# A change to a kernel

A Trainium2 kernel in raw Bass. Each change is traced through the code before it is run; then its result is given, and at the end why.

## The inputs

From the reference program:

~~~python
kernel_name = 'mk_sandwich_d1_jaxref_r8_140a74'
~~~

The reference program's inputs, by name, type and shape:

~~~text
L0_attn_x: float32 [2, 1024, 128]
L0_attn_wq: float32 [128, 1024]
L0_attn_wk_down: float32 [128, 64]
L0_attn_wv_down: float32 [128, 64]
L0_attn_wk_up: float32 [32, 128]
L0_attn_wv_up: float32 [32, 128]
L0_attn_wo: float32 [1024, 128]
L0_ffn_gate_weight: float32 [32, 128]
L0_ffn_gate_bias: float32 [32]
L0_ffn_w_gate: float32 [32, 128, 64]
L0_ffn_w_up: float32 [32, 128, 64]
L0_ffn_w_down: float32 [32, 64, 128]
L0_ffn_shared_w_gate: float32 [128, 64]
L0_ffn_shared_w_up: float32 [128, 64]
L0_ffn_shared_w_down: float32 [64, 128]
L0_ffn_anchor_w_gate: float32 [16, 128, 32]
L0_ffn_anchor_w_up: float32 [16, 128, 32]
L0_ffn_anchor_w_down: float32 [16, 32, 128]
~~~

## The kernel

This version passes the check below. Parts that the changes do not touch are left out, as marked.

~~~python
from contextlib import ExitStack
import concourse.bass as bass
from concourse import mybir
ACT = mybir.ActivationFunctionType
ALU = mybir.AluOpType
AX = mybir.AxisListType
F32 = mybir.dt.float32
F32R = mybir.dt.float32r
BF16 = mybir.dt.bfloat16
U32 = mybir.dt.uint32
P = 128
B, T, D = 2, 1024, 128
HEADS, GROUPS, HD, LAT = 8, 2, 128, 32
REP = HEADS // GROUPS
CH = 512
TPC = CH // P
CPB = T // CH
NCH = B * CPB
NT = B * T // P
SCALE = HD ** -0.5
EPS = 1e-5
QROWS = 3 * LAT
KROWS = QROWS + 3
MASK = -1e30
E, EI = 32, 64
L, LI = 16, 32
SI = 64
EG, ETOP, GTOP = 4, 6, 2
EPG = E // EG
ET, LT = E * EI // P, L * LI // P
MT = ET + LT + 1
WROWS = 3 * E + L
ROUTED_SCALE, ANCHOR_ALPHA = 0.2, 0.1
BIG = 3.0e38
SENTINEL = 3.2e38
BLOCKS = [(b, c, g) for b in range(B) for c in range(CPB) for g in range(GROUPS)]
NB = len(BLOCKS)
SLOTS = 3
KTBUF = 3
EXP_LAG = 1
PV_LAG = 2
QRING = 3
MISC_KINDS = ("xT", "kproj", "vproj", "proj", "shift", "rb", "post_out", "post_T", "post_logits", "post_cwT", "fin_T")
ROUTE_STEPS = 6
QUIET = ("load", "wsplit", "post_add", "fin_add")
TAKES = {"xn_mom": {"ln"}, "post_out": {"ln", "misc"}, "fin_T": {"ln", "misc"}}
GIVES = {"xT": {"ln"}, "post_nrm": {"misc"}, "post_T": {"ln"}, "fin_nrm": {"misc"}, "fin_add": {"ln"}}
def make_timeline():
    line = []
    slots = 0
    held = set()
    agenda = []
    def put(ev):
        line.append(ev)
        held.update(TAKES.get(ev[0], ()))
        held.difference_update(GIVES.get(ev[0], ()))
    def chain(*steps):
        agenda.append([slots + steps[0][0], list(steps)])
    def may(ev):
        needs = set(TAKES.get(ev[0], ()))
        if ev[0] in MISC_KINDS:
            needs.add("misc")
        return not needs & held
    def tick(limit=1):
        for c in list(agenda):
            while c[1] and c[0] <= slots and may(c[1][0][1]):
                ev = c[1][0][1]
                loud = ev[0] not in QUIET
                if loud and limit == 0:
                    break
                limit -= loud
                put(ev)
                c[1].pop(0)
                if c[1]:
                    c[0] = slots + c[1][0][0]
            if not c[1]:
                agenda.remove(c)
    def slot(ev):
        nonlocal slots
        put(ev)
        slots += 1
        if ev[0] == "p1":
            exps.append([slots + EXP_LAG, ev[1:]])
        while exps and exps[0][0] <= slots:
            put(("exp", *exps.pop(0)[1]))
        if ev[0] == "p2" and ev[3] == 1:
            n, kt = ev[1:3]
            steps = [(0, ("pv", n, kt))]
            if kt == block_kts(n) - 1:
                steps.append((2, ("yl", n)))
                if BLOCKS[n][2] == GROUPS - 1:
                    steps += post(n // GROUPS)
            pvs.append([slots + PV_LAG, steps])
        if pvs and pvs[0][0] <= slots:
            steps = pvs.pop(0)[1]
            put(steps[0][1])
            if steps[1:]:
                agenda.insert(0, [slots + steps[1][0], steps[1:]])
        tick()
    def post(m):
        return ([(1, ("post_out", m)), (2, ("post_mom", m)), (2, ("post_nrm", m)), (0, ("post_add", m)), (3, ("post_mom2", m)),
                 (2, ("post_nrm2", m)), (2, ("post_T", m)), (3, ("post_logits", m)), (2, ("route", m, 0))]
                + [(1, ("route", m, r)) for r in range(1, ROUTE_STEPS)] + [(2, ("post_cwT", m))])
    def tokens(c):
        return [(1, ("xn_mom", c)), (2, ("xn_nrm", c)), (2, ("xT", c)), (2, ("kproj", c)), (2, ("vproj", c))]
    pvs = []
    exps = []
    def p1(n):
        width = 1 if BLOCKS[n][1] else 2
        return [("p1", n, i, j, width) for i in range(TPC) for j in range(0, REP, width)]
    for ev in [("xn_mom", 0), ("xn_nrm", 0), ("xT", 0), ("setup_T",), ("kproj", 0), ("setup_am",), ("proj", 0), ("vproj", 0), ("load", 0)]:
        put(ev)
    chain((2, ("proj", 1)))
    chain(*tokens(1))
    for ev in p1(0):
        slot(ev)
    while exps:
        put(("exp", *exps.pop(0)[1]))
    chain((0, ("split", 0)), (1, ("shift", 0)), (1, ("rs", 0)), (1, ("rb", 0)))
    while any(c[1][0][1][0] in ("split", "shift", "rs", "rb") for c in agenda):
        slots += 1
        tick(2)
    for n in range(NB):
        a = [("p2", n, kt, p) for kt in range(block_kts(n)) for p in range(2)]
        b = p1(n + 1) if n + 1 < NB else []
        if n + 2 < NB:
            chain((1, ("proj", n + 2)))
        if n < 2:
            chain(*tokens(n + 2))
        if n in (2, 4):
            which = n // 2 - 1
            chain(*[(2, ("wsplit", which, t)) for t in range(0, MT, 3)], *([(0, ("load", 1))] if which == 0 else []))
        tail = 4 if len(a) == 8 else 6
        lead = len(a) - tail
        done = 0
        for x, ev in enumerate(a):
            want = len(b) if x >= lead else -(-len(b) * (x + 1) // lead)
            while done < want:
                slot(b[done])
                done += 1
                if done == len(b):
                    agenda.insert(0, [slots + 1, [(0, ("split", n + 1)), (1, ("shift", n + 1)), (1, ("rs", n + 1)), (2, ("rb", n + 1))]])
            slot(ev)
    while pvs:
        slots += 1
        steps = pvs.pop(0)[1]
        put(steps[0][1])
        if steps[1:]:
            agenda.insert(0, [slots + steps[1][0], steps[1:]])
    while any(c[1][0][1][0] == "yl" for c in agenda):
        slots += 1
        tick()
    for k in range(NCH * MT + 2):
        if k < NCH * MT:
            put(("gu", k // MT, k % MT))
        if k >= 2:
            m, t = divmod(k - 2, MT)
            put(("down", m, t))
            if t == MT - 1:
                put(("fin_copy", m))
                chain((2, ("fin_T", m)), (3, ("fin_mom", m)), (2, ("fin_nrm", m)), (0, ("fin_add", m)))
        slots += 2
        tick()
    while agenda:
        slots += 1
        tick()
    return line
def block_kts(n):
    return TPC * (BLOCKS[n][1] + 1)
TIMELINE = make_timeline()
SLOT_ORDER = [e for e in TIMELINE if e[0] in ("p1", "p2")]
SLOT = {ev: u for u, ev in enumerate(SLOT_ORDER)}
EXP = {("p1" if ev[0] == "exp" else "p2", *ev[1:]): k for k, ev in enumerate(e for e in TIMELINE if e[0] in ("exp", "p2"))}
P1_LAST = {ev[1]: ev for ev in SLOT_ORDER if ev[0] == "p1"}
MISC = {ev: k for k, ev in enumerate(e for e in TIMELINE if e[0] in MISC_KINDS)}
P1 = {ev: k for k, ev in enumerate(e for e in TIMELINE if e[0] == "p1")}
KT = {ev: k for k, ev in enumerate(e for e in TIMELINE if e[0] == "pv")}
LN = {ev: k for k, ev in enumerate(e for e in TIMELINE if e[0] in ("xn_mom", "post_mom", "post_mom2", "fin_mom"))}
WSPLITS = range(0, MT, 3)
def build(nc, x, wq, wk_down, wv_down, wk_up, wv_up, wo, gate_weight, gate_bias, w_gate, w_up, w_down,
          shared_w_gate, shared_w_up, shared_w_down, anchor_w_gate, anchor_w_up, anchor_w_down, out):
    with ExitStack() as ctx:
        def sb(name, shape, dt=F32):
            return ctx.enter_context(nc.sbuf_tensor(name, shape, dt))
        def sem(name):
            return ctx.enter_context(nc.semaphore(name))
        x_sb = sb("x_sb", [P, NT, D])
        xT_hi = sb("xT_hi", [P, NT * P], F32R)
        xT_lo = sb("xT_lo", [P, NT * P], F32R)
        kst = sb("kst", [P, GROUPS, B * T], F32R)
        qst = sb("qst", [P, QRING, REP, CH], F32R)
        v_sb = sb("v_sb", [P, NT, GROUPS * LAT])
        q_hi = sb("q_hi", [P, CH], F32R)
        q_lo = sb("q_lo", [P, CH], F32R)
        k_hi = sb("k_hi", [GROUPS * LAT, CH], F32R)
        k_lo = sb("k_lo", [GROUPS * LAT, CH], F32R)
        probs = sb("probs", [P, KTBUF, REP, CH])
        ylat = sb("ylat", [P, GROUPS, CH])
        raw = sb("raw", [P, 3 * HEADS * HD])
        w_hi = sb("w_hi", [P, 2, MT, P], F32R)
        w_lo = sb("w_lo", [P, 2, MT, P], F32R)
# ... lines 202 to 206 left out
        smallT = sb("smallT", [P, 3 * E])
        a_s = sb("a_s", [P, HEADS * LAT])
        a_hi = sb("a_hi", [P, HEADS * LAT], F32R)
        a_lo = sb("a_lo", [P, HEADS * LAT], F32R)
        m_sb = sb("m_sb", [P, GROUPS, D])
        gwT_hi = sb("gwT_hi", [P, E], F32R)
        gwT_lo = sb("gwT_lo", [P, E], F32R)
# ... lines 214 to 224 left out
        rsum = sb("rsum", [P, TPC, REP])
        rsum_w = sb("rsum_w", [P, TPC, REP, LAT])
        nm_rest = sb("nm_rest", [P, 2, TPC, REP])
        nm3 = sb("nm3", [P, TPC, 3, REP], BF16)
        shift_rows = sb("shift_rows", [3 * REP, 2, CH], F32R)
        rb = sb("rb", [P, 2, CH])
        stats = sb("stats", [P, TPC, 6])
        mv = sb("mv", [P, TPC, 2])
# ... lines 233 to 254 left out
        cwT = sb("cwT", [WROWS, NCH, CH], BF16)
        moe = probs[:].rearrange("p a j n -> p (a j) n")
        oT = moe[:, 6, :]
        y_out = ylat[:].rearrange("p r (t d) -> p r t d", d=D)
# ... lines 259 to 262 left out
        ps = ctx.enter_context(nc.psum_tensor("ps", [P, 6, CH], F32))
        acc = ctx.enter_context(nc.psum_tensor("acc", [P, CH], F32))
        misc = ctx.enter_context(nc.psum_tensor("misc", [P, CH], F32))
        misc_bf = misc[:].bitcast(BF16)
        def slot(u):
            return ps[:, 2 * (u % SLOTS):2 * (u % SLOTS) + 2, :]
# ... lines 269 to 299 left out
        pv_done = sem("pv_done")
# ... lines 301 to 315 left out
        HILO = {ev: k for k, ev in enumerate(e for e in TIMELINE if e[0] in ("xT", "kproj", "proj", "post_T"))}
# ... lines 317 to 320 left out
        def _(sp):
            def load_inner(experts, anchors, shared):
                sp.dma_start(w_raw[:, 0:ET, :].rearrange("p t (e i) -> p (t e) i", i=EI), experts.rearrange("e d i -> d e i")).then_inc(gu_w_in, 16)
                sp.dma_start(w_raw[:, ET:ET + LT, :].rearrange("p t (e i) -> p (t e) i", i=LI), anchors.rearrange("e d i -> d e i")).then_inc(gu_w_in, 16)
                for r in range(2):
                    sp.dma_start(w_raw[:, MT - 1, SI * r:SI * r + SI], shared).then_inc(gu_w_in, 16)
            for c in range(NCH):
                if c == 1:
                    sp.dma_start(wkv[:, 0:GROUPS * LAT], wk_down).then_inc(kv_w_in, 16)
                    sp.dma_start(wkv[:, GROUPS * LAT:], wv_down).then_inc(kv_w_in, 16)
                    sp.dma_start(small[:, 0, :], wk_up).then_inc(up_w_in, 16)
                    sp.dma_start(small[:, 1, :], wv_up).then_inc(up_w_in, 16)
# ... lines 333 to 340 left out
            for ev in TIMELINE:
# ... lines 342 to 345 left out
                elif ev == ("load", 1):
                    sp.wait_ge(split_done, len(WSPLITS))
                    load_inner(w_up, anchor_w_up, shared_w_up)
                elif kind == "kproj":
                    c = ev[1]
                    sp.wait_ge(lo_ready, HILO[ev] + 1)
                    for g in range(GROUPS):
                        rows = slice(LAT * g, LAT * g + LAT)
                        for r, part in enumerate((k_hi, k_lo, k_hi)):
                            sp.dma_start(kst[LAT * r:LAT * r + LAT, g, CH * c:CH * c + CH].bitcast(F32), part[rows, :].bitcast(F32)).then_inc(k_in[c], 16)
                elif kind == "proj":
                    n = ev[1]
                    sp.wait_ge(lo_ready, HILO[ev] + 1)
                    if n >= QRING:
                        last = n - QRING
                        sp.wait_ge(slot_full, SLOT["p2", last, block_kts(last) - 1, 1] + 1)
                    for r, part in enumerate((q_hi, q_hi, q_lo)):
                        for j in range(REP):
                            sp.dma_start(qst[LAT * r:LAT * r + LAT, n % QRING, j, :].bitcast(F32), part[LAT * j:LAT * j + LAT, :].bitcast(F32)).then_inc(q_in[n % QRING], 16)
                elif kind == "shift":
                    n = ev[1]
# ... lines 367 to 376 left out
        def _(pool):
            links = [0]
            def link(ins):
                links[0] += 1
                ins.then_inc(pool_link, 1)
                pool.wait_ge(pool_link, links[0])
# ... lines 383 to 386 left out
            def rstd_of(ev):
                pool.wait_ge(var_ready, LN[ev] + 1)
                link(nc.gpsimd.tensor_scalar(var_eps[:], mv[:, :, 1], EPS, None, ALU.add))
                nc.gpsimd.tensor_tensor(rstd[:], var_eps[:], half[:].to_broadcast([P, TPC]), ALU.pow).then_inc(rstd_ready, 1)
# ... lines 391 to 413 left out
            nc.gpsimd.iota(anchor_lo[:], pattern=[[E // L, L]], base=0, channel_multiplier=0,
                           allow_small_or_imprecise_dtypes=True).then_inc(consts, 1)
            link(nc.gpsimd.memset(lower[:], 0.0))
            nc.gpsimd.affine_select(out=lower[:], in_=lower[:], compare_op=ALU.is_ge, fill=1.0, base=0,
# ... lines 418 to 420 left out
            nc.gpsimd.tensor_scalar(wd[:, ET:ET + LT, :], wd[:, ET:ET + LT, :], ANCHOR_ALPHA, None, ALU.mult).then_inc(anchors_scaled, 1)
            for ev in TIMELINE:
                kind = ev[0]
                if ev in LN and ev not in (("xn_mom", 0), ("xn_mom", 1)):
                    rstd_of(ev)
                elif kind == "post_add":
# ... lines 427 to 436 left out
                elif kind == "wsplit":
                    _, a, t = ev
                    if t == 0:
                        pool.wait_ge(gu_w_in, 16 * 4 * (a + 1))
                    ts = slice(t, min(MT, t + 3))
                    link(nc.gpsimd.tensor_copy(w_hi[:, a, ts, :], w_raw[:, ts, :]))
                    nc.gpsimd.tensor_tensor(w_lo[:, a, ts, :], w_raw[:, ts, :], w_hi[:, a, ts, :].bitcast(F32), ALU.subtract).then_inc(split_done, 1)
        CONSTS = 10
        @block.scalar
        def _(act):
            def evacuate_hi(ev, dst, src):
                act.wait_ge(misc_full, MISC[ev] + 1)
                nc.scalar.activation(dst, src, ACT.Copy).then_inc(hi_ready, 1)
            for ev in TIMELINE:
                kind = ev[0]
                if kind == "setup_T":
                    act.wait_ge(wT_full, 2)
                    nc.scalar.activation(wqT, ps[:, 0:2, :].rearrange("p a (h d) -> p (a h) d", d=D), ACT.Copy).then_inc(wqT_ready, 1)
                elif kind in ("xT", "post_T"):
                    c = ev[1]
                    evacuate_hi(ev, xT_hi[:, CH * c:CH * c + CH], misc[:])
                elif kind == "kproj":
                    c = ev[1]
                    if c >= 1:
                        act.wait_ge(k_in[c - 1], 16 * 3 * GROUPS)
                    evacuate_hi(ev, k_hi[:], misc[0:GROUPS * LAT, :])
                elif kind == "proj":
                    n = ev[1]
                    if n >= 1:
                        act.wait_ge(q_in[(n - 1) % QRING], 16 * 3 * REP * ((n - 1) // QRING + 1))
                    evacuate_hi(ev, q_hi[:], misc[:])
                elif kind == "exp":
                    _, n, i, j, width = ev
                    p1 = ("p1", *ev[1:])
                    keys = CH * BLOCKS[n][1] + P * (i + 1)
                    act.wait_ge(nmax_ready, P1[p1] + 1)
                    for r in range(width):
                        scores = slot(SLOT[p1]).rearrange("p a n -> p (a n)")[:, CH * r:CH * r + keys]
                        last = nc.scalar.activation(scores, scores, ACT.Exp, bias=nmax[:, n % 2, i, j + r:j + r + 1],
                                                    accum_out=sums[:, n % 2, i, j + r:j + r + 1])
                    last.then_inc(slot_free, 1)
                elif kind == "p2":
                    _, n, kt, p = ev
                    u = SLOT[ev]
                    off = P * max(0, kt - TPC * BLOCKS[n][1])
                    k = KT["pv", n, kt]
                    act.wait_ge(slot_full, u + 1)
                    if k >= KTBUF:
                        act.wait_ge(pv_done, k - KTBUF + 1)
                    nc.scalar.activation(probs[:, k % KTBUF, 2 * p:2 * p + 2, off:CH], slot(u)[:, :, 0:CH - off], ACT.Exp).then_inc(slot_free, 1)
                elif kind == "post_logits":
                    act.wait_ge(misc_full, MISC[ev] + 1)
                    nc.scalar.activation(enx[:].rearrange("p t e -> p (t e)"), misc[:, 0:TPC * E], ACT.Exp, scale=-1.0).then_inc(logits_read, 1)
                elif kind == "gu":
                    _, m, t = ev
                    k = MT * m + t
                    rows = SI if t == MT - 1 else P
                    act.wait_ge(gu_full, k + 1)
                    if k == 0:
                        act.wait_ge(pv_done, len(KT))
                    nc.scalar.activation(moe[0:rows, k % 2, :], ps[0:rows, 3 * (k % 2), :], ACT.Silu).then_inc(silu_ready, 1)
                elif kind == "fin_copy":
                    m = ev[1]
                    act.wait_ge(down_done, MT * (m + 1))
                    if m >= 1:
                        act.wait_ge(misc_full, MISC["fin_T", m - 1] + 1)
                    nc.scalar.activation(oT, acc[:], ACT.Copy).then_inc(oT_ready, 1)
        @block.vector
        def _(dve):
            links = [0]
            def link(ins):
                links[0] += 1
                ins.then_inc(vec_link, 1)
                dve.wait_ge(vec_link, links[0])
            def moments(src):
                for t in range(TPC):
                    last = nc.vector.bn_stats(stats[:, t, :], src[:, t, :])
                link(last)
                for t in range(TPC):
                    last = nc.vector.bn_aggr(mv[:, t, :], stats[:, t, :])
                last.then_inc(var_ready, 1)
            def normalise(ev, mom, src):
                k = NORMED[ev]
                dve.wait_ge(rstd_ready, LN[mom] + 1)
                if k:
# ... lines 522 to 526 left out
                    elif before == "post_nrm2":
                        dve.wait_ge(misc_full, MISC["post_T", m] + 1)
                    else:
                        dve.wait_ge(y_ready, m + 1)
                for t in range(TPC):
# ... lines 532 to 534 left out
            def evacuate_lo(ev, dst, src, hi):
                dve.wait_ge(misc_full, MISC[ev] + 1)
                dve.wait_ge(hi_ready, HILO[ev] + 1)
                nc.vector.tensor_tensor(dst, src, hi.bitcast(F32), ALU.subtract).then_inc(lo_ready, 1)
            def halves(dst_hi, dst_lo, src):
                link(nc.vector.tensor_copy(dst_hi, src))
                return nc.vector.tensor_tensor(dst_lo, src, dst_hi.bitcast(F32), ALU.subtract)
            for ev in TIMELINE:
# ... lines 543 to 556 left out
                elif kind == "setup_am":
                    dve.wait_ge(small_ready, 1)
                    link(halves(gwT_hi[:], gwT_lo[:], smallT[:, 2 * E:3 * E]))
                    dve.wait_ge(am_full, 1)
                    link(nc.vector.tensor_scalar(a_s[:], ps[:, 3, 0:HEADS * LAT], SCALE, None, ALU.mult))
                    link(halves(a_hi[:], a_lo[:], a_s[:]))
                    dve.wait_ge(am_full, 2)
                    nc.vector.tensor_copy(m_sb[:].rearrange("p g d -> p (g d)"), ps[:, 4, 0:GROUPS * D]).then_inc(setup_done, 1)
                elif kind == "xT":
                    c = ev[1]
                    evacuate_lo(ev, xT_lo[:, CH * c:CH * c + CH], misc[:], xT_hi[:, CH * c:CH * c + CH])
                elif kind == "kproj":
                    c = ev[1]
                    evacuate_lo(ev, k_lo[:], misc[0:GROUPS * LAT, :], k_hi[:])
                elif kind == "proj":
                    n = ev[1]
                    evacuate_lo(ev, q_lo[:], misc[:], q_hi[:])
                elif kind == "vproj":
                    c = ev[1]
                    dve.wait_ge(misc_full, MISC[ev] + 1)
                    nc.vector.tensor_copy(v_sb[:, TPC * c:TPC * c + TPC, :].rearrange("p t l -> p (t l)"),
                                          misc[:, 0:TPC * GROUPS * LAT]).then_inc(misc_free, 1)
                elif kind == "p1":
                    _, n, i, j, width = ev
                    u = SLOT[ev]
                    keys = CH * BLOCKS[n][1] + P * (i + 1)
                    dve.wait_ge(slot_full, u + 1)
                    if width == 1:
                        scores = slot(u).rearrange("p a n -> p (a n)")[:, 0:keys]
                    else:
                        scores = slot(u)[:, :, 0:keys]
                    nc.vector.tensor_reduce(nmax[:, n % 2, i, j:j + width], scores, AX.X, ALU.max, negate=True).then_inc(nmax_ready, 1)
                elif kind == "split":
                    n = ev[1]
                    dve.wait_ge(nmax_ready, P1[P1_LAST[n]] + 1)
                    if n >= 1:
                        dve.wait_ge(misc_full, MISC["shift", n - 1] + 1)
                    left = nmax[:, n % 2]
                    for part in range(3):
# ... lines 596 to 600 left out
                        link(nc.vector.tensor_tensor(nm_rest[:, part], left, nm3[:, :, part, :], ALU.subtract))
                        left = nm_rest[:, part]
                elif kind == "shift":
                    n = ev[1]
                    dve.wait_ge(misc_full, MISC[ev] + 1)
                    if n >= 2:
                        dve.wait_ge(shift_in[(n - 2) % QRING], 48 * ((n - 2) // QRING + 1))
                    nc.vector.tensor_copy(shift_rows[:, n % 2, :], misc[0:3 * REP, :]).then_inc(shift_ready, 1)
                elif kind == "rs":
                    n = ev[1]
                    dve.wait_ge(slot_free, EXP[P1_LAST[n]] + 1)
                    link(nc.vector.reciprocal(rsum[:], sums[:, n % 2]))
                    if n >= 1:
                        dve.wait_ge(misc_full, MISC["rb", n - 1] + 1)
                    nc.vector.tensor_copy(rsum_w[:], rsum[:].unsqueeze(3).to_broadcast([P, TPC, REP, LAT])).then_inc(rsum_ready, 1)
                elif kind == "rb":
                    n = ev[1]
                    dve.wait_ge(misc_full, MISC[ev] + 1)
                    if n >= 2:
                        dve.wait_ge(ylat_ready, n - 1)
                    nc.vector.tensor_copy(rb[:, n % 2, :], misc[:]).then_inc(misc_free, 1)
                elif kind == "yl":
                    n = ev[1]
                    b, c, g = BLOCKS[n]
                    dve.wait_ge(pv_done, KT["pv", n, block_kts(n) - 1] + 1)
                    dve.wait_ge(misc_free, FREED["rb", n] + 1)
                    if n >= GROUPS:
                        dve.wait_ge(misc_full, MISC["post_out", n // GROUPS - 1] + 1)
                    nc.vector.tensor_tensor(ylat[:, g, :], acc[:], rb[:, n % 2, :], ALU.mult).then_inc(ylat_ready, 1)
                elif kind == "post_mom":
                    m = ev[1]
                    dve.wait_ge(misc_full, MISC["post_out", m] + 1)
                    moments(misc[:].rearrange("p (t d) -> p t d", d=D))
                elif kind == "post_nrm":
                    m = ev[1]
                    normalise(ev, ("post_mom", m), misc[:].rearrange("p (t d) -> p t d", d=D))
                elif kind == "post_mom2":
                    m = ev[1]
                    dve.wait_ge(resid_ready, m + 1)
                    moments(x_sb[:, TPC * m:TPC * m + TPC, :])
                elif kind == "post_nrm2":
                    m = ev[1]
                    normalise(ev, ("post_mom2", m), x_sb[:, TPC * m:TPC * m + TPC, :])
                elif kind == "post_T":
                    m = ev[1]
                    evacuate_lo(ev, xT_lo[:, CH * m:CH * m + CH], misc[:], xT_hi[:, CH * m:CH * m + CH])
                elif kind == "route":
                    _, m, step = ev
                    if step == 0:
# ... lines 650 to 711 left out
                elif kind == "gu":
                    _, m, t = ev
                    k = MT * m + t
                    rows = SI if t == MT - 1 else P
                    bank = 3 * (k % 2)
                    dve.wait_ge(silu_ready, k + 1)
                    if k >= 2:
                        dve.wait_ge(down_done, k - 1)
                    if t == MT - 1:
                        nc.vector.tensor_tensor(moe[0:rows, 4 + k % 2, :], moe[0:rows, k % 2, :], ps[0:rows, bank + 1, :], ALU.mult).then_inc(h_ready, 1)
                    else:
                        link(nc.vector.tensor_tensor(moe[:, 2 + k % 2, :], moe[:, k % 2, :], ps[:, bank + 1, :], ALU.mult))
                        nc.vector.tensor_tensor(moe[:, 4 + k % 2, :], moe[:, 2 + k % 2, :], ps[:, bank + 2, :], ALU.mult).then_inc(h_ready, 1)
# ... lines 725 to 728 left out
                elif kind == "fin_nrm":
                    m = ev[1]
                    normalise(ev, ("fin_mom", m), misc[:].rearrange("p (t d) -> p t d", d=D))
        @block.tensor
        def _(pe):
            def misc_turn(ev):
# ... lines 735 to 746 left out
                elif before[0] in ("post_out", "fin_T"):
                    pe.wait_ge(normed_ready, NORMED[before[0].replace("out", "nrm").replace("T", "nrm"), before[1]] + 1)
                else:
                    pe.wait_ge(misc_free, FREED[before] + 1)
            def three(dst, lhs, rhs):
                nc.tensor.matmul(dst, lhs[0], rhs[0], start=True, stop=False)
                nc.tensor.matmul(dst, lhs[0], rhs[1], start=False, stop=False)
                return nc.tensor.matmul(dst, lhs[1], rhs[0], start=False, stop=True)
            for ev in TIMELINE:
                kind = ev[0]
                if kind == "setup_T":
                    pe.wait_ge(up_w_in, 16 * 3)
                    for r in range(3):
                        last = nc.tensor.transpose(ps[:, 2, E * r:E * r + E], small[:, r, :], ident[0:E, 0:E])
                    last.then_inc(wT_full, 1)
                    pe.wait_ge(attn_w_in, 16 * 2)
                    for h in range(HEADS):
                        last = nc.tensor.transpose(ps[:, h // 4, D * (h % 4):D * (h % 4) + D], wq_sb[:, HD * h:HD * h + HD], ident[:])
                    last.then_inc(wT_full, 1)
                elif kind == "setup_am":
                    pe.wait_ge(wqT_ready, 1)
                    pe.wait_ge(small_ready, 1)
                    for h in range(HEADS):
                        last = nc.tensor.matmul(ps[:, 3, LAT * h:LAT * h + LAT], wqT[:, h, :], smallT[:, 0:LAT], start=True, stop=True)
                    last.then_inc(am_full, 1)
                    for h in range(HEADS):
                        g, j = h // REP, h % REP
                        last = nc.tensor.matmul(ps[LAT * j:LAT * j + LAT, 4, D * g:D * g + D], smallT[:, E:E + LAT], wo_sb[:, h, :], start=True, stop=True)
                    last.then_inc(am_full, 1)
                elif kind in ("xT", "post_T"):
                    if kind == "xT" and ev[1] == 0:
                        pe.wait_ge(consts, 1)
                    pe.wait_ge(normed_ready, NORMED["xn_nrm" if kind == "xT" else "post_nrm2", ev[1]] + 1)
                    misc_turn(ev)
                    for t in range(TPC):
                        last = nc.tensor.transpose(misc[:, P * t:P * t + P], normed[:, t, :], ident[:])
                    last.then_inc(misc_full, 1)
                elif kind == "kproj":
                    c = ev[1]
                    cols = slice(CH * c, CH * c + CH)
                    misc_turn(ev)
                    if c == 0:
                        pe.wait_ge(wkv_ready, 1)
                    pe.wait_ge(lo_ready, HILO["xT", c] + 1)
                    three(misc[:], (wkv_hi[:], wkv_lo[:]), (xT_hi[:, cols], xT_lo[:, cols])).then_inc(misc_full, 1)
                elif kind == "vproj":
                    c = ev[1]
                    misc_turn(ev)
                    wv = slice(GROUPS * LAT, 2 * GROUPS * LAT)
                    for t in range(TPC):
                        cols = slice(CH * c + P * t, CH * c + P * t + P)
                        last = three(misc[:, GROUPS * LAT * t:GROUPS * LAT * (t + 1)], (xT_hi[:, cols], xT_lo[:, cols]), (wkv_hi[:, wv], wkv_lo[:, wv]))
                    last.then_inc(misc_full, 1)
                elif kind == "proj":
                    n = ev[1]
                    b, c, g = BLOCKS[n]
                    m = CPB * b + c
                    cols = slice(CH * m, CH * m + CH)
                    heads = slice(REP * LAT * g, REP * LAT * (g + 1))
                    misc_turn(ev)
                    if n == 0:
                        pe.wait_ge(setup_done, 1)
                    pe.wait_ge(lo_ready, HILO["xT", m] + 1)
                    three(misc[:], (a_hi[:, heads], a_lo[:, heads]), (xT_hi[:, cols], xT_lo[:, cols])).then_inc(misc_full, 1)
                elif kind == "p1":
                    _, n, i, j, width = ev
                    b, c, g = BLOCKS[n]
                    u = SLOT[ev]
                    keys = CH * c + P * (i + 1)
                    if (i, j) == (0, 0):
                        pe.wait_ge(q_in[n % QRING], 16 * 3 * REP * (n // QRING + 1))
                        for cc in range(c + 1):
                            pe.wait_ge(k_in[CPB * b + cc], 16 * 3 * GROUPS)
                        pe.wait_ge(consts, 6)
                    if u >= SLOTS:
                        pe.wait_ge(slot_free, EXP[SLOT_ORDER[u - SLOTS]] + 1)
                    for r in range(width):
                        lhs = qst[0:QROWS, n % QRING, j + r, P * i:P * i + P]
                        for h in range(c + 1):
                            cols = min(CH, keys - CH * h)
                            at = T * b + CH * h
                            nc.tensor.matmul(slot(u)[:, r + h, 0:cols], lhs, kst[0:QROWS, g, at:at + cols], start=True, stop=(h < c))
                        last = nc.tensor.matmul(slot(u)[:, r + c, P * i:P * i + P], ident_bf[:], mask1[:], start=False, stop=True)
                    last.then_inc(slot_full, 1)
                elif kind == "shift":
                    n = ev[1]
                    misc_turn(ev)
                    pe.wait_ge(nm3_ready, n + 1)
                    for i in range(TPC):
                        last = nc.tensor.matmul(misc[0:3 * REP, P * i:P * i + P], nm3[:, i].rearrange("p a j -> p (a j)"), ident_bf[:], start=True, stop=True)
                    last.then_inc(misc_full, 1)
                elif kind == "rb":
                    n = ev[1]
                    misc_turn(ev)
                    pe.wait_ge(rsum_ready, n + 1)
                    for i in range(TPC):
                        last = nc.tensor.transpose(misc[:, P * i:P * i + P], rsum_w[:, i].rearrange("p j l -> p (j l)"), ident[:])
                    last.then_inc(misc_full, 1)
                elif kind == "p2":
                    _, n, kt, p = ev
                    b, c, g = BLOCKS[n]
                    u = SLOT[ev]
                    diag = kt >= TPC * c
                    off = P * max(0, kt - TPC * c)
                    if (kt, p) == (0, 0):
                        pe.wait_ge(shift_in[n % QRING], 48 * (n // QRING + 1))
                    pe.wait_ge(slot_free, EXP[SLOT_ORDER[u - SLOTS]] + 1)
                    at = T * b + P * kt
                    for r in range(2):
                        j = 2 * p + r
                        last = nc.tensor.matmul(slot(u)[:, r, 0:CH - off], kst[0:KROWS, g, at:at + P], qst[0:KROWS, n % QRING, j, off:CH], start=True, stop=not diag)
                        if diag:
                            last = nc.tensor.matmul(slot(u)[:, r, 0:P], ident_bf[:], mask2[:], start=False, stop=True)
                    last.then_inc(slot_full, 1)
                elif kind == "pv":
                    _, n, kt = ev
                    b, c, g = BLOCKS[n]
                    k = KT[ev]
                    off = P * max(0, kt - TPC * c)
                    pe.wait_ge(slot_free, EXP["p2", n, kt, 1] + 1)
                    if kt == 0 and n >= 1:
                        pe.wait_ge(ylat_ready, n)
                    if kt == 0:
                        for cc in range(c + 1):
                            pe.wait_ge(misc_free, FREED["vproj", CPB * b + cc] + 1)
                    for j in range(REP):
                        last = nc.tensor.matmul(acc[LAT * j:LAT * j + LAT, off:CH], v_sb[:, (T // P) * b + kt, LAT * g:LAT * g + LAT], probs[:, k % KTBUF, j, off:CH],
                                                start=(kt == 0), stop=(kt == block_kts(n) - 1))
                    last.then_inc(pv_done, 1)
                elif kind == "post_out":
                    m = ev[1]
                    misc_turn(ev)
                    pe.wait_ge(ylat_ready, GROUPS * (m + 1))
                    for t in range(TPC):
                        for g in range(GROUPS):
                            last = nc.tensor.matmul(misc[:, D * t:D * t + D], ylat[:, g, P * t:P * t + P], m_sb[:, g, :], start=(g == 0), stop=(g == GROUPS - 1))
                    last.then_inc(misc_full, 1)
                elif kind == "post_logits":
                    m = ev[1]
                    misc_turn(ev)
                    pe.wait_ge(lo_ready, HILO["post_T", m] + 1)
                    for t in range(TPC):
                        cols = slice(CH * m + P * t, CH * m + P * t + P)
                        last = three(misc[:, E * t:E * t + E], (xT_hi[:, cols], xT_lo[:, cols]), (gwT_hi[:], gwT_lo[:]))
                    last.then_inc(misc_full, 1)
                elif kind == "post_cwT":
                    m = ev[1]
                    misc_turn(ev)
                    pe.wait_ge(weights_ready, m + 1)
                    for t in range(TPC):
                        last = nc.tensor.transpose(misc_bf[0:WROWS, P * t:P * t + P], weights[:, t, :], ident_bf[:])
                    last.then_inc(misc_full, 1)
                elif kind == "gu":
                    _, m, t = ev
                    k = MT * m + t
                    bank = 3 * (k % 2)
                    cols = slice(CH * m, CH * m + CH)
                    if k == 0:
                        pe.wait_ge(split_done, 2 * len(WSPLITS))
                        pe.wait_ge(slot_free, len(SLOT))
                    if t == 0:
                        pe.wait_ge(cwT_ready, m + 1)
# ... lines 909 to 911 left out
                    for a in range(2):
                        last = three(ps[:, bank + a, :], (w_hi[:, a, t, :], w_lo[:, a, t, :]), (xT_hi[:, cols], xT_lo[:, cols]))
                    if t < MT - 1:
                        last = nc.tensor.matmul(ps[:, bank + 2, :], sel[:, t, :], cwT[:, m, :], start=True, stop=True)
                    last.then_inc(gu_full, 1)
                elif kind == "down":
                    _, m, t = ev
                    k = MT * m + t
                    rows = SI if t == MT - 1 else P
                    pe.wait_ge(h_ready, k + 1)
                    if k == 0:
                        pe.wait_ge(anchors_scaled, 1)
                        pe.wait_ge(ylat_ready, NB)
                    if t == 0 and m >= 1:
                        pe.wait_ge(oT_ready, m)
                    nc.tensor.matmul(acc[:], wd[0:rows, t, :], moe[0:rows, 4 + k % 2, :], start=(t == 0), stop=(t == MT - 1)).then_inc(down_done, 1)
                elif kind == "fin_T":
                    m = ev[1]
                    misc_turn(ev)
                    pe.wait_ge(oT_ready, m + 1)
                    for t in range(TPC):
                        last = nc.tensor.transpose(misc[:, P * t:P * t + P], oT[:, P * t:P * t + P], ident[:])
                    last.then_inc(misc_full, 1)
MISC_ORDER = sorted(MISC, key=MISC.get)
FREED = {ev: k for k, ev in enumerate(e for e in MISC_ORDER if e[0] in ("vproj", "rb"))}
NORMED_ORDER = [e for e in TIMELINE if e[0] in ("xn_nrm", "post_nrm", "post_nrm2", "fin_nrm")]
NORMED = {ev: k for k, ev in enumerate(NORMED_ORDER)}
_NAMES = ["attn_x", "attn_wq", "attn_wk_down", "attn_wv_down", "attn_wk_up", "attn_wv_up", "attn_wo", "ffn_gate_weight", "ffn_gate_bias",
          "ffn_w_gate", "ffn_w_up", "ffn_w_down", "ffn_shared_w_gate", "ffn_shared_w_up", "ffn_shared_w_down", "ffn_anchor_w_gate",
          "ffn_anchor_w_up", "ffn_anchor_w_down"]
def kernel(**inputs):
# ... lines 943 to 947 left out
    for name in _NAMES:
        a = np.ascontiguousarray(inputs[f"L0_{name}"])
        arrays[f"in_{name}"] = a
        args.append(nc.dram_tensor(f"in_{name}", a.shape, mybir.dt.from_np(a.dtype), kind="ExternalInput").ap())
    args.append(nc.dram_tensor("result", (B, T, D), F32, kind="ExternalOutput").ap())
# ... lines 953 to 956 left out
~~~

## The check

Each version is built for the chip and then run in the instruction-level simulator with its race detector on. The run must end, and the outputs must be finite and agree with the reference within bounds. A version can fail by a data race, a semaphore race, a deadlock, NaN or inf, wrong values, a read of memory that it has not written, or a refusal by the build. The simulator fills memory that was never written with NaN and refuses most reads of bytes that still belong to an earlier tile.

## Change 1, to the kernel above

~~~diff
--- before.py
+++ after.py
@@ -37,8 +37,9 @@
 NB = len(BLOCKS)
 SLOTS = 3
 KTBUF = 3
-EXP_LAG = 1
+EXP_LAG = 2
 PV_LAG = 2
+YL_LAG = 1
 QRING = 3
 MISC_KINDS = ("xT", "kproj", "vproj", "proj", "shift", "rb", "post_out", "post_T", "post_logits", "post_cwT", "fin_T")
 ROUTE_STEPS = 6
@@ -61,12 +62,12 @@
         if ev[0] in MISC_KINDS:
             needs.add("misc")
         return not needs & held
-    def tick(limit=1):
+    def tick(limit=1, tensor=True):
         for c in list(agenda):
             while c[1] and c[0] <= slots and may(c[1][0][1]):
                 ev = c[1][0][1]
                 loud = ev[0] not in QUIET
-                if loud and limit == 0:
+                if loud and (limit == 0 or (ev[0] in MISC_KINDS and not tensor)):
                     break
                 limit -= loud
                 put(ev)
@@ -75,6 +76,15 @@
                     c[0] = slots + c[1][0][0]
             if not c[1]:
                 agenda.remove(c)
+    def product():
+        ev = pvs.pop(0)[1]
+        put(ev)
+        n, kt, h = ev[1:]
+        if (kt, h) == (block_kts(n) - 1, 1):
+            steps = [(YL_LAG, ("yl", n))]
+            if BLOCKS[n][2] == GROUPS - 1:
+                steps += post(n // GROUPS)
+            agenda.insert(0, [slots + steps[0][0], steps])
     def slot(ev):
         nonlocal slots
         put(ev)
@@ -84,19 +94,11 @@
         while exps and exps[0][0] <= slots:
             put(("exp", *exps.pop(0)[1]))
         if ev[0] == "p2" and ev[3] == 1:
-            n, kt = ev[1:3]
-            steps = [(0, ("pv", n, kt))]
-            if kt == block_kts(n) - 1:
-                steps.append((2, ("yl", n)))
-                if BLOCKS[n][2] == GROUPS - 1:
-                    steps += post(n // GROUPS)
-            pvs.append([slots + PV_LAG, steps])
-        if pvs and pvs[0][0] <= slots:
-            steps = pvs.pop(0)[1]
-            put(steps[0][1])
-            if steps[1:]:
-                agenda.insert(0, [slots + steps[1][0], steps[1:]])
-        tick()
+            pvs.extend([slots + PV_LAG + h, ("pv", ev[1], ev[2], h)] for h in range(2))
+        due = bool(pvs) and pvs[0][0] <= slots
+        if due:
+            product()
+        tick(1, not due)
     def post(m):
         return ([(1, ("post_out", m)), (2, ("post_mom", m)), (2, ("post_nrm", m)), (0, ("post_add", m)), (3, ("post_mom2", m)),
                  (2, ("post_nrm2", m)), (2, ("post_T", m)), (3, ("post_logits", m)), (2, ("route", m, 0))]
@@ -143,10 +145,7 @@
             slot(ev)
     while pvs:
         slots += 1
-        steps = pvs.pop(0)[1]
-        put(steps[0][1])
-        if steps[1:]:
-            agenda.insert(0, [slots + steps[1][0], steps[1:]])
+        product()
     while any(c[1][0][1][0] == "yl" for c in agenda):
         slots += 1
         tick()
@@ -174,7 +173,7 @@
 P1_LAST = {ev[1]: ev for ev in SLOT_ORDER if ev[0] == "p1"}
 MISC = {ev: k for k, ev in enumerate(e for e in TIMELINE if e[0] in MISC_KINDS)}
 P1 = {ev: k for k, ev in enumerate(e for e in TIMELINE if e[0] == "p1")}
-KT = {ev: k for k, ev in enumerate(e for e in TIMELINE if e[0] == "pv")}
+PV = {ev: k for k, ev in enumerate(e for e in TIMELINE if e[0] == "pv")}
 LN = {ev: k for k, ev in enumerate(e for e in TIMELINE if e[0] in ("xn_mom", "post_mom", "post_mom2", "fin_mom"))}
 WSPLITS = range(0, MT, 3)
 def build(nc, x, wq, wk_down, wv_down, wk_up, wv_up, wo, gate_weight, gate_bias, w_gate, w_up, w_down,
@@ -479,10 +478,10 @@
                     _, n, kt, p = ev
                     u = SLOT[ev]
                     off = P * max(0, kt - TPC * BLOCKS[n][1])
-                    k = KT["pv", n, kt]
+                    k = PV["pv", n, kt, 0] // 2
                     act.wait_ge(slot_full, u + 1)
                     if k >= KTBUF:
-                        act.wait_ge(pv_done, k - KTBUF + 1)
+                        act.wait_ge(pv_done, 2 * (k - KTBUF + 1))
                     nc.scalar.activation(probs[:, k % KTBUF, 2 * p:2 * p + 2, off:CH], slot(u)[:, :, 0:CH - off], ACT.Exp).then_inc(slot_free, 1)
                 elif kind == "post_logits":
                     act.wait_ge(misc_full, MISC[ev] + 1)
@@ -493,7 +492,7 @@
                     rows = SI if t == MT - 1 else P
                     act.wait_ge(gu_full, k + 1)
                     if k == 0:
-                        act.wait_ge(pv_done, len(KT))
+                        act.wait_ge(pv_done, len(PV))
                     nc.scalar.activation(moe[0:rows, k % 2, :], ps[0:rows, 3 * (k % 2), :], ACT.Silu).then_inc(silu_ready, 1)
                 elif kind == "fin_copy":
                     m = ev[1]
@@ -622,7 +621,7 @@
                 elif kind == "yl":
                     n = ev[1]
                     b, c, g = BLOCKS[n]
-                    dve.wait_ge(pv_done, KT["pv", n, block_kts(n) - 1] + 1)
+                    dve.wait_ge(pv_done, PV["pv", n, block_kts(n) - 1, 1] + 1)
                     dve.wait_ge(misc_free, FREED["rb", n] + 1)
                     if n >= GROUPS:
                         dve.wait_ge(misc_full, MISC["post_out", n // GROUPS - 1] + 1)
@@ -859,19 +858,21 @@
                             last = nc.tensor.matmul(slot(u)[:, r, 0:P], ident_bf[:], mask2[:], start=False, stop=True)
                     last.then_inc(slot_full, 1)
                 elif kind == "pv":
-                    _, n, kt = ev
+                    _, n, kt, h = ev
                     b, c, g = BLOCKS[n]
-                    k = KT[ev]
+                    k = PV[ev] // 2
                     off = P * max(0, kt - TPC * c)
+                    half_cols = (CH - off) // 2
+                    cols = slice(off + half_cols * h, off + half_cols * (h + 1))
                     pe.wait_ge(slot_free, EXP["p2", n, kt, 1] + 1)
-                    if kt == 0 and n >= 1:
+                    if kt == 0 and h == 0 and n >= 1:
                         pe.wait_ge(ylat_ready, n)
                     if kt == 0:
                         for cc in range(c + 1):
                             pe.wait_ge(misc_free, FREED["vproj", CPB * b + cc] + 1)
                     for j in range(REP):
-                        last = nc.tensor.matmul(acc[LAT * j:LAT * j + LAT, off:CH], v_sb[:, (T // P) * b + kt, LAT * g:LAT * g + LAT], probs[:, k % KTBUF, j, off:CH],
-                                                start=(kt == 0), stop=(kt == block_kts(n) - 1))
+                        last = nc.tensor.matmul(acc[LAT * j:LAT * j + LAT, cols], v_sb[:, (T // P) * b + kt, LAT * g:LAT * g + LAT], probs[:, k % KTBUF, j, cols],
+                                                start=(kt == 0 and h == 0), stop=(kt == block_kts(n) - 1 and h == 1))
                     last.then_inc(pv_done, 1)
                 elif kind == "post_out":
                     m = ev[1]
~~~

### Trace

1. The diff, hunk by hunk.
 - Constants: `EXP_LAG` 1 to 2, new `YL_LAG = 1`.
 - `tick(limit=1, tensor=True)`: a loud event in `MISC_KINDS` is held back when `tensor` is false.
 - New `product()`: pops one half-product and, after the last one of a block, puts a `yl` chain at the front of `agenda`.
 - `slot`: two `pvs` entries per key tile, due at `slots + 2` and `slots + 3`, then `tick(1, not due)`.
 - The drain `while pvs` calls `product()`.
 - `KT` becomes `PV`, with two entries per tile; `pv_done` waits are scaled in ACT (`p2`, `gu`) and in DVE (`yl`).
 - PE `pv`: column halves of `acc` (PSUM) and `probs`; `start` only on `kt == 0 and h == 0`.

2. Does `EXP_LAG = 2` outrun three slots? A p1 at position u puts its exp at the end of slot u+2, before `tick`. PE at position u+3 waits on `EXP[SLOT_ORDER[u]] + 1`, which is already in the timeline. Slot u+2's own ACT work waits only for PE work issued before u+3. The lag is exactly at its limit and closes.

3. Is `start=False` on `kt == 0, h == 1` a stale accumulation? At kt=0, off=0, so the halves are columns 0:256 and 256:512. The h=0 matmul of head j writes quadrant j with start. The Trainium skill (PSUM) says that this clears the written bits of the whole 2 KiB bank on that quadrant, so the h=1 matmul overwrites. Later tiles with off=128, 256, 384 have halves of 192, 128, 64 columns, which together cover off:512. It closes.

4. Are the `pv_done` counts right? Tile k is finished at count 2k+2. ACT, reusing a probs buffer for tile k, waits for `2 * (k - KTBUF + 1)`, which is 2 for k=3, so both halves of tile 0 are done. `yl` waits for the h=1 index plus 1. `gu` waits for `len(PV)`. ylat_ready is checked on h=0 only, but h=1 follows on the same PE stream. These close.

5. The new `tensor` gate: `if loud and (limit == 0 or (ev[0] in MISC_KINDS and not tensor))`. Each engine walks TIMELINE in order, so an event that waits on another must come after it. Which misc events have deadlines? Among others, `shift(n)` must precede `p2(n,0,0)`, `proj(n)` must precede `p1(n)`, and `rb(n)` must precede `yl(n)`.
 Two halves per two p2 slots means that a run of back-to-back p2 slots has a half due on every slot, and then no misc event is placed.

6. First trips. After the opening, slots = 12. In block 0's loop, p1 and p2 mix two to one. Slot 13 puts proj 2; slot 18 is p2(0,0,1), with halves due at 20 and 21; the last p1 of block 1 is at 23. Slot 24 puts split 1, slot 25 (nothing due) puts shift 1, slot 26 puts rs 1, and rb 1 is due at 28. Slots 26 to 31 all have a half due, so rb 1 is held. yl 0 goes in at 32, and rb 1 at 33. yl 1 comes only much later, at about 56. So a late rb is rescued here by the p1 slots of the next loop, which thin out the products.

7. Middle trip, n=3, where block 4's last p1 comes one p2 earlier. The last p1 is at 100, split 4 at 101 beside a half, shift 4 is held at 102 by a half and is put at 103. `p2(4,0,0)` is at 111, so shift still precedes it. rb 4 is held from 106, then by `post_out 1` taking misc, and is put at 118; yl 4 is at 128. proj 6 is put at 119, before p1(6) begins at 125. These close.

8. Last trip: block 7. In the n=6 loop there are 16 p2 slots, lead 10, and 16 p1 of block 7. The last p1 comes just before a[9] = p2(6,4,1). Call that p2's slot s (174 by this count).
 - s: split 7. The halves of tile 4 are due at s+2 and s+3.
 - s+1: shift 7, nothing due.
 - s+2: rs 7, half due; the chain `(2, ("rb", n + 1))` makes rb 7 due at s+4.
 - p2(6,5,1) is at s+2, so halves at s+4, s+5; p2(6,6,1) at s+4, halves s+6, s+7; p2(6,7,1) at s+6, halves s+8, s+9.
 Then n=7: `b = p1(n + 1) if n + 1 < NB else []` is empty. There are no p1 slots: p2(7,0,0) is at s+7, p2(7,0,1) at s+8 with halves due at s+10, s+11, and so on up to p2(7,7,1) at s+22, halves s+24, s+25. Every slot from s+2 to s+22 has a half due, so `tick(1, not due)` has tensor false each time and rb 7 is never placed.

9. Does the drain place it? `while pvs: slots += 1; product()` calls no tick. The final half, (7, 7, 1), runs `agenda.insert(0, ...)` with yl 7 due one slot later. Next: `while any(c[1][0][1][0] == "yl" for c in agenda): slots += 1; tick()`. The limit is 1 and the front chain is yl 7, which is loud, so it is put and the limit becomes 0. rb 7, later in `agenda`, breaks on `limit == 0`. yl 7 therefore precedes rb 7 in TIMELINE. The next front event, post_out 3, also takes misc first; rb 7 follows only after that is given back.

10. What does the machine do with that order? DVE at yl 7 executes `dve.wait_ge(misc_free, FREED["rb", n] + 1)`. The increment that brings misc_free to that count is `nc.vector.tensor_copy(rb[:, n % 2, :], misc[:]).then_inc(misc_free, 1)`, in DVE's own rb 7 branch, later on the same stream. The other misc_free increments shown, vproj and the earlier rb copies, are the lower indices of FREED, so the threshold cannot be met without rb 7. DVE blocks on itself; PE then stops at post_out 3, which waits for ylat_ready 8. Could a left-out line add a misc_free increment? The index scheme counts only vproj and rb, so nothing printed suggests one.

11. Does timeline building itself fail? rb 7 is placed later once post_nrm 3 gives misc back, so `FREED["rb", 7]` exists and the loops end. misc_turn is partly left out, but the yl wait stands without it.

12. Weighing: the written-bit use, halves and counts hold. The order of yl 7 before rb 7 follows from fixed Python scheduling, so it occurs on every run. The forecast is a hang of the vector stream at the last block's `yl`.

Verdict before the run: it deadlocks (chance of passing: 3 in 100).

### Result

The version deadlocked.

~~~text
DeadlockException: Deadlock detected!
simulate(): machine quiescent with 64 timeline(s) still parked — deadlock:
  core 0 I-1003: parked on SemWait { wait: SyncWait { sync_type: semaphore, id: 148, ant_name: Some("gu_full"), wait_mode: sem_ge_imm, wait_value: Some(2), wait_reg: None }, receive_overhead_ns: 8 }
  core 0 I-2083: parked on SemWait { wait: SyncWait { sync_type: semaphore, id: 122, ant_name: Some("misc_free"), wait_mode: sem_ge_imm, wait_value: Some(12), wait_reg: None }, receive_overhead_ns: 11 }
  core 0 I-247: parked on SemWait { wait: SyncWait { sync_type: semaphore, id: 153, ant_name: Some("y_ready"), wait_mode: sem_ge_imm, wait_value: Some(1), wait_reg: None }, receive_overhead_ns: 0 }
[cut]
~~~

## Trying a fix

Steps 8 to 10 found it. The wait on `misc_free` for 12 is yl 7's: four vproj and eight rb, rb 7 the twelfth. `gu_full` 2 and `y_ready` 1 are downstream; the message is cut. `may` must hold each yl until its rb is placed, which keeps the gate.

~~~diff
--- before.py
+++ after.py
@@ -62,5 +62,5 @@
         if ev[0] in MISC_KINDS:
             needs.add("misc")
-        return not needs & held
+        return not needs & held and (ev[0] != "yl" or ("rb", ev[1]) in line)
     def tick(limit=1, tensor=True):
         for c in list(agenda):
~~~

In the loop after the drain, the first `tick` skips yl 7 and places rb 7; the next places yl 7, so the vector stream frees misc before it waits. Earlier blocks already have rb before yl, so their order stays. The risk is the never-reached tail: a pending `post_cwT`, post 3 and the fin chains share misc and ln, and a race or a second wait may show there. Their count of ticks before `gu` of chunk 3 looks ample. Chance of passing: 88 in 100.

The patched version passed the check.

The pass confirms that yl 7 ahead of rb 7 was the fault. The new condition in `may` cures it on every path that places a yl; it was not run on a chip. The gate and half-products stay, but rb 7 still waits until block 7's products are placed, so that overlap is given up. `shift` before `p2` and `proj` before `p1` have no such guard. The try's reading of `y_ready` rests on left-out lines.

## Why change 1 failed

Every engine walks `TIMELINE` in order, so the event that raises a semaphore has to precede, in that list, an event of the same engine that waits for it. The rule comes from the code. Before the change, `slot` called `tick()` with no gate, so a product did not hold back a due rb. The Trainium skill (PSUM) gives VectorE's queue as strict FIFO, and its page on hangs names an unsatisfiable wait as a cause, so a chip would hang too (not run).

The trace in hindsight. The forecast was right. Steps 8 to 10 decided it, and they hold. Step 5's general rule, that an event that waits on another must come after it, is too strict: on two engines the waiting event may come first in the list, unless a chain of waits leads back to its own engine. The three orders that it names are needed, because in each the wait depends on an earlier event of the same engine. Step 10 did not state the threshold. It also omitted that gu 0 falls between yl 7 and post_out 3, which fits ACT having passed its own gu 0. The failing run fits step 10's reading that no unseen line adds a `misc_free` increment. Step 11 rightly rested nothing on the partly unseen misc_turn. The failing run compared no outputs, so it said nothing certain about the values in step 3. The patched version keeps `EXP_LAG = 2`, the written-bit use and the halved counts and passed, which agrees with steps 2 to 4, and no second fault showed.

To carry over. When a scheduler that builds in-order engine streams gains a rule that can hold an event back, trace the last block and the drain loops, where relief slots are gone, and check that each producer is still placed before any event of its own engine that waits on it, directly or through another engine.
